# A change to a kernel

A Trainium2 kernel in Tile for eight cores. Each change is traced through the code before it is run; then its result is given, and at the end why.

## The inputs

From the reference program:

~~~python
kernel_name = 'mk_macaron_d1_jaxref_r8_658e68'
_drawn_inputs = setup_float32
def setup_float32(seed: int=0):
    np.random.seed(seed)
    _w = jnp.asarray
    def _L0_attn_setup():
        import jax, jax.numpy as jnp
        import numpy as np
        D_MODEL = 128
        N_HEADS = 16
        HEAD_DIM = D_MODEL // N_HEADS
        SCALE = HEAD_DIM ** (-0.5)
        def apply_rotary(x):
            seq_len = x.shape[-2]
            freqs = 10000.0 ** (jnp.arange(0, HEAD_DIM, 2.0, dtype=jnp.float32) / HEAD_DIM)
            t = jnp.arange(seq_len, dtype=jnp.float32)
            angles = t[:, None] * freqs[None, :]
            sin = jnp.sin(angles)[None, None]
            cos = jnp.cos(angles)[None, None]
            x1, x2 = (x[..., ::2], x[..., 1::2])
            return jnp.concatenate([x1 * cos - x2 * sin, x2 * cos + x1 * sin], axis=-1)
        key = jax.random.key(0)
        ks = jax.random.split(key, 5)
        B, T = (2, 256)
        std = D_MODEL ** (-0.5)
        return {'x': jax.random.normal(ks[0], (B, T, D_MODEL), dtype=jnp.float32), 'qkv_w': jax.random.normal(ks[1], (D_MODEL, 3 * D_MODEL), dtype=jnp.float32) * std, 'qkv_b': jnp.zeros((3 * D_MODEL,), dtype=jnp.float32), 'out_w': jax.random.normal(ks[2], (D_MODEL, D_MODEL), dtype=jnp.float32) * std, 'out_b': jnp.zeros((D_MODEL,), dtype=jnp.float32)}
    _L0_attn_in = _L0_attn_setup()
    def _L0_ffn_setup():
        import jax, jax.numpy as jnp
        import numpy as np
        B, T, C = (4, 256, 128)
        E, F, K = (8, 256, 2)
        key = jax.random.key(0)
        k0, k1, k2, k3 = jax.random.split(key, 4)
        s = lambda d: 1.0 / np.sqrt(d)
        x = jax.random.normal(k0, (B, T, C), dtype=jnp.float32)
        Wr = jax.random.normal(k1, (E, C), dtype=jnp.float32) * s(C)
        W1 = jax.random.normal(k2, (E, 2 * F, C), dtype=jnp.float32) * s(C)
        W2 = jax.random.normal(k3, (E, C, F), dtype=jnp.float32) * s(F)
        return {'x': x, 'Wr': Wr, 'W1': W1, 'W2': W2}
    _L0_ffn_in = _L0_ffn_setup()
    _d = {'L0_attn_x': _L0_attn_in['x'], 'L0_attn_qkv_w': _L0_attn_in['qkv_w'], 'L0_attn_qkv_b': _L0_attn_in['qkv_b'], 'L0_attn_out_w': _L0_attn_in['out_w'], 'L0_attn_out_b': _L0_attn_in['out_b'], 'L0_ffn_Wr': _L0_ffn_in['Wr'], 'L0_ffn_W1': _L0_ffn_in['W1'], 'L0_ffn_W2': _L0_ffn_in['W2']}
    _x0 = _d['L0_attn_x']
    _d['L0_attn_x'] = jax.random.normal(jax.random.fold_in(jax.random.key(0), 1), (4, 1024, 128), dtype=_x0.dtype)
    del _x0
    return _d
def setup_float32(seed=0):
    import zlib
    import numpy as np
    out = dict(_drawn_inputs(seed))
    spreads = {'L0_attn_qkv_b': (0.0, 0.1), 'L0_attn_out_b': (0.0, 0.1)}
    factors = {}
    for name, (base, spread) in spreads.items():
        noise = np.random.default_rng([zlib.crc32(name.encode()), seed]).standard_normal(out[name].shape)
        drawn = base * np.exp(spread * noise) if base else spread * noise
        out[name] = jnp.asarray(drawn.astype(out[name].dtype))
    for name, factor in factors.items():
        out[name] = (out[name] * factor).astype(out[name].dtype)
    return out
def setup_inputs():
    return {k: jnp.asarray(v).astype(jnp.bfloat16) for k, v in setup_float32(0).items()}
~~~

## The kernel

This version passes the check below. Parts that the changes do not touch are left out, as marked.

~~~python
from contextlib import ExitStack
import numpy as np
import ml_dtypes
import concourse.bass as bass
import concourse.tile as tile
from concourse import mybir
from concourse.mybir import EngineType
from concourse.libnrt import (
    TRN2_NUM_CORES_PER_NODE,
    PhysicalAddress,
    get_dma_mask_from_physical,
    logical_to_physical_core_id,
)
from concourse.kernels.custom_comms.operand import DstId, remote_transfer
AF = mybir.ActivationFunctionType
ALU = mybir.AluOpType
BF = mybir.dt.bfloat16
F32 = mybir.dt.float32
I32 = mybir.dt.int32
NODE = TRN2_NUM_CORES_PER_NODE
GROUP = [list(range(8))]
SCALE = 8.0 ** -0.5
SAFE = 64.0
def input_shard_spec():
    return {"L0_attn_x": (("core_a", "core_b"), "hbm", None)}
def host_consts():
    f32 = np.float32
    freqs = np.array([1.0, 10.0, 100.0, 1000.0], f32)
    t = np.arange(1024, dtype=f32)
    ang = (t[:, None] * freqs[None, :]).astype(f32).astype(np.float64)
    cos, sin = np.cos(ang), np.sin(ang)
    tab = np.zeros((2, 128, 2, 512), f32)
    for half in range(2):
        tok = half * 512 + (4 * np.arange(128)[None, :] + np.arange(4)[:, None]).reshape(-1)
        for p in range(128):
            s, i = (p % 8) // 4, p % 4
            tab[half, p, 0] = cos[tok, i]
            tab[half, p, 1] = sin[tok, i] * (-1.0 if s == 0 else 1.0)
    ident = np.eye(128).astype(ml_dtypes.bfloat16)
    mask = np.zeros((128, 16), f32)
    for p in range(128):
        mask[p, p // 8] = 1.0
    return tab, ident, mask
def phys_of(arm, rank):
    first = arm.logical - arm.logical % 8
    return logical_to_physical_core_id(first + rank, arm.node_id_4, trn_type="TRN2")
def kernel(tc, ins, outs):
    nc = tc.nc
    out = outs[0]
    x = ins["L0_attn_x"]
    qkv_w, qkv_b = ins["L0_attn_qkv_w"], ins["L0_attn_qkv_b"]
    out_w, out_b = ins["L0_attn_out_w"], ins["L0_attn_out_b"]
    wr, w1, w2 = ins["L0_ffn_Wr"], ins["L0_ffn_W1"], ins["L0_ffn_W2"]
    tab_np, ident_np, mask_np = host_consts()
    tab_d = nc.inline_tensor(tab_np, name="ropetab")
    ident_d = nc.inline_tensor(ident_np, name="ident")
    mask_d = nc.inline_tensor(mask_np, name="hmask")
    pid = nc.sync.partition_id()
    same = all(
        logical_to_physical_core_id(k, 0, trn_type="TRN2") == logical_to_physical_core_id(k, 1, trn_type="TRN2")
        for k in range(NODE)
    )
    n_arms = NODE if same else 4 * NODE
    QG = [(0, 0), (0, 1), (1, 0), (1, 1)]
    OG = [(0, 1), (1, 2), (3, 1)]
    with ExitStack() as st:
        cp = st.enter_context(tc.sbuf_pool(name="const", bufs=1))
        wp = st.enter_context(tc.sbuf_pool(name="work", bufs=2))
        cur = {}
        last_sil = []
        def psum_phase(a, b):
            if "st" in cur:
                cur["st"].close()
            cur["st"] = ExitStack()
            for tags in (a, b):
                pool = cur["st"].enter_context(tc.psum_pool(name="ps", bufs=1, reuse_waits="tile"))
                for tag, bufs in tags.items():
                    cur[tag] = (pool, bufs)
            cur["map"] = {}
            for tags in (a, b):
                for tag, bufs in tags.items():
                    if tag in "gc":
                        cur[tag][0].tile([128, 512], F32, name=tag, bufs=bufs)
        def slot(tag, shape, dt):
            tag = cur["map"].get(tag, tag)
            pool, bufs = cur[tag]
            return pool.tile(shape, dt, name=tag, bufs=bufs)
        def order(after, before):
            tc.add_manual_dep(
                after.ins, before.ins.name, mybir.DependencyInfo(mybir.DependencyClass.NoSync, mybir.DependencyReason.DATA)
            )
        def drain(gen):
            while True:
                try:
                    next(gen)
                except StopIteration as end:
                    return end.value
        yp = st.enter_context(tc.psum_pool(name="yp", bufs=1, reuse_waits="tile"))
        psum_phase({"g": 2, "c": 2}, {"v": 2})
        xb = cp.tile([128, 4, 128], BF, name="xb")
        nc.sync.dma_start(out=xb[:], in_=x[0].rearrange("(p t) c -> p t c", t=4))
        ident = cp.tile([128, 128], BF, name="ident")
        nc.scalar.dma_start(out=ident[:], in_=ident_d[:, :])
        wrn = cp.tile([8, 128], BF, name="wrn")
        nc.scalar.dma_start(out=wrn[:], in_=wr[:, :])
        w1T = [cp.tile([128, 2, 2, 2, 128], BF, name=f"w1T{k}") for k in range(4)]
        w2T = [cp.tile([128, 8, 128], BF, name=f"w2T{b}") for b in range(2)]
        w1f = w1.rearrange("e f c -> (e f) c")
        w2f = w2.rearrange("e c f -> (e c) f")
        def load_w1(k):
            nc.sync.dma_start_transpose(
                out=w1T[k][:].rearrange("p e v b f -> p (e v b f)"), in_=w1f[k * 1024 : (k + 1) * 1024, :]
            )
        def load_w2(b):
            nc.sync.dma_start_transpose(out=w2T[b][:].rearrange("p e c -> p (e c)"), in_=w2f[:, b * 128 : (b + 1) * 128])
        load_w1(0)
        load_w1(1)
        load_w1(2)
        load_w1(3)
        load_w2(0)
        load_w2(1)
        Qm = [cp.tile([128, 16, 256], BF, name=f"Qm{g}") for g in range(2)]
        for g in range(2):
            nc.gpsimd.memset(Qm[g][:].bitcast(F32), 0.0)
        wqkv = cp.tile([128, 384], BF, name="wqkv")
        nc.gpsimd.dma_start(out=wqkv[:], in_=qkv_w[:, :])
        brow = cp.tile([1, 512], BF, name="brow")
        nc.gpsimd.dma_start(out=brow[:, 0:384], in_=qkv_b[None, :])
        nc.gpsimd.dma_start(out=brow[:, 384:512], in_=out_b[None, :])
        tab = cp.tile([128, 2, 512], F32, name="tab")
        nc.sync.dma_start(out=tab[:], in_=tab_d[bass.ds(pid % 2, 1), :, :, :].rearrange("o p a n -> p (o a) n"))
        bvc = cp.tile([128, 1], BF, name="bvc")
        nc.sync.dma_start(out=bvc[:], in_=qkv_b[256:384].rearrange("(p o) -> p o", o=1))
        hmask = cp.tile([128, 16], F32, name="hmask")
        nc.gpsimd.dma_start(out=hmask[:], in_=mask_d[:, :])
        wo = cp.tile([128, 128], BF, name="wo")
        nc.gpsimd.dma_start(out=wo[:], in_=out_w[:, :])
        def w1s(e, v, b):
            return w1T[e // 2][:, e % 2, v, b, :]
        def w2s(e, b):
            return w2T[b][:, e, :]
        epst = cp.tile([128, 1], F32, name="epst")
        nc.vector.memset(epst[:], 1e-5)
        mhalf = cp.tile([128, 4], F32, name="mhalf")
        nc.vector.memset(mhalf[:], -0.5)
        onec = cp.tile([128, 1], BF, name="onec")
        nc.vector.memset(onec[:], 1.0)
        ones = cp.tile([1, 128], BF, name="ones")
        nc.vector.memset(ones[:], 1.0)
        zeros = cp.tile([128, 512], BF, name="zeros")
        nc.vector.memset(zeros[:], 0.0)
        wrT = cp.tile([128, 8], BF, name="wrT")
        x1 = [cp.tile([128, 2, 128], F32, name=f"x1_{g}") for g in range(2)]
        x2 = [cp.tile([128, 1, 128], F32, name=f"x2_{q}") for q in range(4)]
        res = [cp.tile([128, nt, 128], BF, name=f"res{o}") for o, (_, nt) in enumerate(OG)]
        gath = [cp.tile([128, 8, nt * 128], BF, name=f"gath{o}") for o, (_, nt) in enumerate(OG)]
        KT = [[cp.tile([128, 256], BF, name=f"KT{s}{g}") for g in range(2)] for s in range(2)]
        VA = [[cp.tile([128, 2, 16, 9], BF, name=f"VA{s}{g}") for g in range(2)] for s in range(2)]
        o_n = [cp.tile([128, 1, 128], BF, name=f"o_n{q}") for q in range(4)]
        for g in range(2):
            nc.gpsimd.memset(VA[0][g][:], 1.0)
        identq = cp.tile([128, 2, 128], BF, name="identq")
        def warm(k, tag, after=None, n=256):
            w = yp.tile([128, n], F32, name=tag)
            for _ in range(k):
                mm = nc.tensor.matmul(w[:], lhsT=zeros[:, 0:128], rhs=zeros[:, 0:n], start=True, stop=True)
                if after is not None:
                    order(mm, after)
            return mm
        def act_table(func, after):
            d = wp.tile([1, 1], F32, name="dummy")
            cur["table"] = nc.scalar.activation(d[:], after, func)
            return cur["table"]
        def rsqrt(var, nt, how, table=AF.Silu, after=None):
            r = wp.tile([128, nt], F32, name="rs_r")
            if how == "act":
                cur["sqrt"] = sq = nc.scalar.activation(r[:], var, AF.Sqrt, bias=epst[:], scale=1.0)
                if after is not None:
                    order(sq, after)
                act_table(table, r[0:1, 0:1])
                r2 = wp.tile([128, nt], F32, name="rs_r2")
                nc.vector.reciprocal(out=r2[:], in_=r[:])
                return r2
            cur["pow"] = nc.gpsimd.tensor_tensor(out=r[:], in0=var, in1=mhalf[:, 0:nt], op=ALU.pow)
            return r
        stats_pow = []
        for i in range(6):
            st_ = cp.tile([128, 2, 9], F32, name=f"stats_pow{i}")
            nc.gpsimd.memset(st_[:, :, 6:8], 0.0)
            nc.gpsimd.memset(st_[:, :, 8:9], 128e-5)
            stats_pow.append(st_)
        def layernorm_T(*args, **kw):
            return drain(layernorm_gen(*args, **kw))
        def layernorm_gen(src, nt, name, how, table=AF.Silu, after=None, keep=None):
            eps_stats = how == "pow"
            stats = stats_pow.pop(0) if eps_stats else wp.tile([128, nt, 6], F32, name="stats")
            width = 9 if eps_stats else 6
            mv = wp.tile([128, nt, 2], F32, name="mv")
            for t in range(nt):
                nc.vector.bn_stats(out=stats[:, t, 0:6], in_=src(t))
            for t in range(nt):
                cur["var"] = nc.vector.bn_aggr(out=mv[:, t, :], in_=stats[:, t, 0:width])
            r = rsqrt(mv[:, :, 1], nt, how, table, after)
            yield
            yield
            if nt == 1:
                yield
            if keep is not None:
                yield
            outs_ = []
            w = min(nt, 2)
            for g in range(nt // w):
                xn = wp.tile([128, w, 128], BF, name="xn")
                pt = slot("c", [128, w * 128], BF)
                for i in range(w):
                    t = w * g + i
                    cur["xn"] = nc.vector.tensor_scalar(
                        out=xn[:, i, :], in0=src(t), scalar1=mv[:, t, 0:1], scalar2=r[:, t : t + 1],
                        op0=ALU.subtract, op1=ALU.mult,
                    )
                    tr = nc.tensor.transpose(pt[:, i * 128 : (i + 1) * 128], xn[:, i, :], ident[:])
                    cur["firsttr" if i == 0 else "tr"] = tr
                    cur["tr3"] = tr
                    if "score" in cur:
                        order(tr, cur["score"])
                xnT = keep or wp.tile([128, w * 128], BF, name=f"xnT{name}", bufs=2)
                cur["xnT"] = nc.vector.tensor_copy(out=xnT[:], in_=pt[:])
                outs_.append(xnT)
            return outs_
        def router(xnTs, nt, dtype=BF):
            lg = slot("c", [128, nt, 8], F32)
            for t in range(nt):
                cur["lg"] = nc.tensor.matmul(
                    lg[:, t, :], lhsT=xnTs[t // 2][:, (t % 2) * 128 : (t % 2) * 128 + 128], rhs=wrT[:], start=True, stop=True
                )
            if "score" in cur:
                order(cur["lg"], cur["score"])
            top = wp.tile([128, nt, 8], F32, name="top")
            for t in range(nt):
                nc.vector.max(out=top[:, t, :], in_=lg[:, t, :])
            ssum = wp.tile([128, nt], F32, name="ssum")
            nc.vector.tensor_add(out=ssum[:], in0=top[:, :, 0], in1=top[:, :, 1])
            th = wp.tile([128, nt, 8], F32, name="th")
            nc.vector.scalar_tensor_tensor(
                out=th[:], in0=lg[:], scalar=2.0, in1=ssum[:, :, None].to_broadcast([128, nt, 8]),
                op0=ALU.mult, op1=ALU.subtract,
            )
            cur["tanh"] = nc.scalar.activation(th[:], th[:], AF.Tanh, scale=0.5)
            mask = wp.tile([128, nt, 8], F32, name="mask")
            if dtype == BF:
                nc.vector.tensor_tensor(out=mask[:], in0=lg[:], in1=top[:, :, 1:2].to_broadcast([128, nt, 8]), op=ALU.is_ge)
            else:
                cur["mask"] = nc.vector.tensor_scalar(
                    out=mask[:, 0], in0=lg[:, 0], scalar1=top[:, 0, 1:2], scalar2=0.25, op0=ALU.is_ge, op1=ALU.mult
                )
            rw = wp.tile([128, nt, 8], dtype, name="rw" if dtype == BF else "rwf", bufs=3)
            cur["rw"] = nc.vector.scalar_tensor_tensor(out=rw[:], in0=th[:], scalar=1.0, in1=mask[:], op0=ALU.add, op1=ALU.mult)
            if dtype == F32:
                cur["rwf"] = cur["rw"]
                rb = wp.tile([128, nt, 8], BF, name="rwb16")
                cur["rw"] = nc.vector.scalar_tensor_tensor(out=rb[:], in0=th[:], scalar=1.0, in1=mask[:], op0=ALU.add, op1=ALU.mult)
                return rw, rb
            return rw
        def start_y(nt, resid, ytag):
            n = nt * 128
            y = yp.tile([128, nt, 128], F32, name=ytag)
            if resid is not None:
                cur["ystart"] = nc.tensor.matmul(y[:], lhsT=ident[:], rhs=resid, start=True, stop=False, skip_group_check=True)
            else:
                cur["ystart"] = nc.tensor.matmul(
                    y[:].rearrange("p t c -> p (t c)"), lhsT=zeros[:, 0:128], rhs=zeros[:, 0:n], start=True, stop=False,
                    skip_group_check=True,
                )
            return y
        def scale_x(xnT, nt, rw, native, path, rtag, k, name="xs", after=None, keep=None):
            n = nt * 128
            epk = 512 // n
            xs = keep or wp.tile([128, epk, n], BF, name=f"{name}{k}")
# ... lines 279 to 291 left out
            else:
                rws = wp.tile([128, epk, n], BF, name="rws", bufs=4)
                cp_ = nc.scalar.copy(out=rws[:], in_=rwb[:])
                if after is not None and k > 0:
                    order(cp_, cur["sqrt"])
# ... lines 297 to 299 left out
        def gate_group(xnT, nt, g, name, after=None, tag="g"):
            epg, n = 2 // nt, nt * 128
            gp = slot(tag, [128, epg, 2, n], F32)
            for i in range(epg):
                for b in range(2):
                    cur["gate"] = mm = nc.tensor.matmul(
                        gp[:, i, b, :], lhsT=w1s(epg * g + i, 1, b), rhs=xnT[:], start=True, stop=True
                    )
                    if after is not None:
                        order(mm, after)
            sil = wp.tile([128, epg, 2, n], BF, name=f"{name}{g}", bufs=1)
            last_sil.append(nc.scalar.activation(sil[:], gp[:], AF.Silu))
            return sil
        def val_group(xs, nt, g, sil, path, spare=None, after=None):
            epg, n = 2 // nt, nt * 128
            epk = 4 // nt
            vp = yp.tile([128, epg, 2, n], F32, name=spare) if spare == "y" else slot(spare or "v", [128, epg, 2, n], F32)
            for i in range(epg):
                e = epg * g + i
                for b in range(2):
                    cur["val"] = nc.tensor.matmul(vp[:, i, b, :], lhsT=w1s(e, 0, b), rhs=xs[e // epk][:, e % epk, :], start=True, stop=True)
                    if after is not None:
                        order(cur["val"], after)
            act = wp.tile([128, epg, 2, n], BF, name="actg", bufs=8)
            if path == "dve":
                cur["act"] = nc.vector.tensor_mul(out=act[:], in0=vp[:], in1=sil[:])
            else:
                vs = wp.tile([128, epg, 2, n], BF, name="vs", bufs=8)
                cur["vs"] = nc.scalar.copy(out=vs[:], in_=vp[:])
                eng = nc.gpsimd if path == "pool" else nc.vector
                cur["act"] = eng.tensor_mul(out=act[:], in0=vs[:], in1=sil[:])
            return act
        def down_group(y, nt, g, act, last=False, after=None):
            epg = 2 // nt
            for i in range(epg):
                e = epg * g + i
                for b in range(2):
                    for t in range(nt):
                        cur["down"] = nc.tensor.matmul(
                            y[:, t, :], lhsT=act[:, i, b, t * 128 : (t + 1) * 128], rhs=w2s(e, b),
                            start=False, stop=(last and b == 1), skip_group_check=True,
                        )
                        if after is not None:
                            order(cur["down"], after)
        def ffn_units(xnT, nt, xs, y):
            n = nt * 128
            epk = 512 // n
            def hidden(e, bs):
# ... lines 348 to 353 left out
                act = wp.tile([128, nb, n], BF, name="act", bufs=4)
                sil = wp.tile([128, nb, n], BF, name="sil", bufs=4)
                tg = wp.tile([128, nb, n], F32, name="tg", bufs=4)
# ... lines 357 to 360 left out
            def down(e, bs, act):
                for i, b in enumerate(bs):
                    for t in range(nt):
                        nc.tensor.matmul(
                            y[:, t, :], lhsT=act[:, i, t * 128 : (t + 1) * 128], rhs=w2s(e, b),
                            start=False, stop=(e == 7 and b == 1), skip_group_check=True,
                        )
# ... lines 368 to 390 left out
        wab = cp.tile([128, 2, 2, 16, 2, 4], BF, name="wab")
        bab = cp.tile([128, 4], F32, name="bab")
        browp = cp.tile([1, 2, 2, 16, 2, 4], BF, name="browp")
        def prep_qkv():
            for j in range(2):
                src = wqkv[:, 128 * j : 128 * j + 128].rearrange("c (h i s) -> c h s i", i=4, s=2)
                nc.gpsimd.tensor_copy(out=wab[:, j, 0], in_=src)
                for s in range(2):
                    nc.gpsimd.tensor_copy(out=wab[:, j, 1, :, s, :], in_=src[:, :, 1 - s, :])
        def prep_brow(after):
            for j in range(2):
                src = brow[:, 128 * j : 128 * j + 128].rearrange("c (h i s) -> c h s i", i=4, s=2)
                order(nc.gpsimd.tensor_copy(out=browp[:, j, 0], in_=src), after)
                for s in range(2):
                    order(nc.gpsimd.tensor_copy(out=browp[:, j, 1, :, s, :], in_=src[:, :, 1 - s, :]), after)
        def prep_bias():
            pb = slot("c", [128, 4], F32)
            for j in range(4):
                mm = nc.tensor.matmul(
                    pb[:, j : j + 1], lhsT=browp[:, j // 2, j % 2].rearrange("c h s i -> c (h s i)"), rhs=ones[0:1, 0:1],
                    start=True, stop=True,
                )
                order(mm, pe["last"])
            return nc.vector.tensor_copy(out=bab[:], in_=pb[:])
        bb = cp.tile([128, 128], F32, name="bb")
        def prep_out_bias():
            pb = slot("c", [128, 128], F32)
            for k, (lhsT, rhs) in enumerate([(bvc[:].to_broadcast([128, 128]), wo[:]), (ones[:], brow[:, 384:512])]):
                mm = nc.tensor.matmul(pb[:], lhsT=lhsT, rhs=rhs, start=(k == 0), stop=(k == 1))
                order(mm, pe["last"])
            cur["bb"] = nc.scalar.copy(out=bb[:], in_=pb[:])
        def residual(grp, y):
            cur["x1"] = nc.vector.tensor_tensor(
                out=x1[grp][:], in0=y[:], in1=bb[:, None, :].to_broadcast([128, 2, 128]), op=ALU.add
            )
        qrs = [cp.tile([128, 256], BF, name=f"qr{g}") for g in range(2)]
        def mask_q(grp, heads):
            for h in heads:
                cur["masked"] = nc.vector.tensor_scalar(
                    out=Qm[grp][:, h, :], in0=qrs[grp][:], scalar1=hmask[:, h : h + 1], scalar2=None, op0=ALU.mult
                )
        def spread_q(grp, heads):
            for h in heads:
                nc.sync.dma_start(out=Qm[grp][8 * h : 8 * h + 8, h, :], in_=qrs[grp][8 * h : 8 * h + 8, :])
        def qkv(grp, y):
# ... lines 436 to 444 left out
            def values():
                vps = slot("c", [128, 2, 128], F32)
                for t in range(2):
                    cur["vmm"] = nc.tensor.matmul(
                        vps[:, t, :], lhsT=layer[:, t * 128 : (t + 1) * 128], rhs=wqkv[:, 256:384], start=True, stop=True
                    )
                copy = nc.scalar.copy if grp == 0 else nc.vector.tensor_copy
                cur["va"] = copy(out=VA[0][grp][:, :, :, 0:8], in_=vps[:].rearrange("p t (h d) -> p t h d", d=8))
            for j in (1, 0):
                pp = slot("c", [128, 2, 256], F32)
# ... lines 455 to 459 left out
                for k in range(2):
                    tt = wp.tile([128, 256], F32, name=f"ab{k}")
# ... lines 462 to 507 left out
        def collect(grps):
            return tc.collective(
                replica_groups=GROUP, shared_outs=[gath[o][:] for o in grps], sems=len(grps), alternate_barrier_sems=True
            )
        def gather(cc, grp, sem):
            gt = gath[grp]
            for arm in tc.SwitchCoreId([mybir.EngineType.Pool], n=n_arms):
                r = arm.logical % 8
                dst = phys_of(arm, 0)
                pa = PhysicalAddress.from_phys(dst)
                mask = get_dma_mask_from_physical(arm.pa.phys, dst)
                bits = [b for b in range(16) if mask >> b & 1]
                use = sum(1 << b for b in bits[:8])
                cc.remote_dma_fused([
                    remote_transfer(
                        dst_ids=[DstId(rid=pa.rid, pnc=pa.pnc)], dma_engine_mask=use, remote_sem=sem.sem,
                        src=res[grp][:].rearrange("p t c -> p (t c)"), dst=gt[:, r, :],
                    )
                ])
                if r == 0:
                    cc.wait_inc(sem, 64, acquire=[gt[:]])
        accs = {}
        def start_acc(q, nt):
            acc = yp.tile([128, nt, 16, 9], F32, name="a")
            mm = nc.tensor.matmul(
                acc[:].rearrange("p q h d -> p (q h d)"), lhsT=zeros[:, 0:128], rhs=zeros[:, 0 : nt * 144],
                start=True, stop=False, skip_group_check=True,
            )
            order(mm, cur["score"])
            for t in range(nt):
                accs[q + t] = (acc, t)
        def attn_chunks(q, nt, blocks):
            return [(q, nt, kts, h, 8 // len(kts) // nt, last) for (kts, last) in blocks for h in range(0, 16, 8 // len(kts) // nt)]
        def scores(ch):
            q, nt, kts, h, nh, last = ch
            grp, t0 = QG[q]
            n = nt * 128
            sp = slot("s", [128, len(kts), nh, n], F32)
            for k, (s, kg, kt) in enumerate(kts):
                cur["score"] = nc.tensor.matmul(
                    sp[:, k, :, :], lhsT=KT[s][kg][:, kt * 128 : kt * 128 + 128],
                    rhs=Qm[grp][:, h : h + nh, t0 * 128 : t0 * 128 + n], start=True, stop=True,
                )
            return sp
        def expo(sp):
            p = wp.tile([128, 1024], BF, name="p", bufs=4)
            cur["exp"] = nc.scalar.activation(p[:], sp[:].rearrange("p k i n -> p (k i n)"), AF.Exp, scale=SCALE)
            return p
        def pv(ch, p):
            q, nt, kts, h0, nh, last = ch
            for i in range(nh):
                h = h0 + i
                for k, (s, kg, kt) in enumerate(kts):
                    for qt in range(nt):
                        c = ((nh * k + i) * nt + qt) * 128
                        cur["pv"] = nc.tensor.matmul(
                            accs[q + qt][0][:, accs[q + qt][1], h, :], lhsT=p[:, c : c + 128],
                            rhs=VA[s][kg][:, kt, h, :], start=False, stop=(last and k == len(kts) - 1), skip_group_check=True,
                        )
        normed = set()
        def normalise(q):
            normed.add(q)
            acc, t = accs[q]
            a = acc[:, t]
            rc = wp.tile([128, 16], F32, name="rc")
            nc.vector.reciprocal(out=rc[:], in_=a[:, :, 8])
            last = nc.vector.tensor_mul(
                out=o_n[q][:].rearrange("p q (h d) -> p (q h) d", d=8), in0=a[:, :, 0:8],
                in1=rc[:, :, None].to_broadcast([128, 16, 8]),
            )
            return last
# ... lines 579 to 592 left out
        def out_proj(q):
            drain(out_proj_gen(q))
        def out_proj_gen(q):
# ... lines 596 to 601 left out
            oT = wp.tile([128, nt * 128], BF, name="oT")
# ... lines 603 to 613 left out
        xnT_keep = {q: cp.tile([128, 128], BF, name=f"xnT_keep{q}") for q in (1, 2)}
        xs_keep = {q: [cp.tile([128, 4, 128], BF, name=f"xs_keep{q}{k}") for k in range(2)] for q in (1, 2)}
        vs_keep = {q: [cp.tile([128, 2, 2, 128], BF, name=f"vs_keep{q}{g}") for g in range(4)] for q in (1, 2)}
        x2_keep = cp.tile([128, 2, 128], F32, name="x2_keep")
        ident32 = cp.tile([128, 128], F32, name="ident32")
# ... lines 619 to 649 left out
        def back(q, ytag, ys):
            box = []
            yield from front_half(q, False, box)
            while q > len(done):
                yield
            yield from ffn_bg(box[0], 1, box[1], ytag, ys)
        def add_res(o, q, y, t=0):
            return nc.vector.tensor_add(out=res[o][:, t : t + 1, :], in0=y, in1=x2[q][:])
        flag = cp.tile([1, 1], I32, name="flag")
        def check_scores():
            bd = cp.tile([128, 16, 8], BF, name="bd")
            first = nc.vector.tensor_copy(out=bd[:], in_=hmask[:, :, None].to_broadcast([128, 16, 8]))
            order(first, cur["qr"])
            am = cp.tile([128, 6], F32, name="am")
# ... lines 664 to 669 left out
            mx = cp.tile([128, 2], F32, name="mx")
            nc.vector.tensor_reduce(out=mx[:, 0:1], in_=am[:, 0:4], axis=mybir.AxisListType.X, op=ALU.max)
            nc.vector.tensor_reduce(out=mx[:, 1:2], in_=am[:, 4:6], axis=mybir.AxisListType.X, op=ALU.max)
            sq = cp.tile([128, 2], BF, name="sq")
# ... lines 674 to 677 left out
            nr = cp.tile([128, 2], F32, name="nr")
            nc.vector.tensor_copy(out=nr[:], in_=nrm[:])
            ok = cp.tile([128, 1], BF, name="ok")
# ... lines 681 to 688 left out
        o_max = [cp.tile([128, 32, 8], BF, name=f"o_max{g}") for g in range(2)]
        def attention_with_max():
            keys = [(s_, kg) for s_ in range(2) for kg in range(2)]
            for g in range(2):
                qv = Qm[g][:].rearrange("p h (t n) -> p (h t) n", t=2)
                with tc.For_i(0, 32) as i:
# ... lines 695 to 697 left out
                    m2 = wp.tile([128, 2], F32, name="half_max")
# ... lines 699 to 702 left out
                    m = wp.tile([128, 1], F32, name="row_max")
                    nc.vector.tensor_reduce(out=m[:], in_=m2[:], axis=mybir.AxisListType.X, op=ALU.max)
                    nm = wp.tile([128, 1], F32, name="neg_max")
                    nc.vector.tensor_scalar(out=nm[:], in0=m[:], scalar1=-SCALE, scalar2=None, op0=ALU.mult)
                    p = wp.tile([128, 2, 512], BF, name="p_max")
# ... lines 708 to 713 left out
                    pT = wp.tile([128, 1024], BF, name="pT")
                    nc.vector.tensor_copy(out=pT[:], in_=pt[:])
                    acc = yp.tile([128, 9], F32, name="y")
# ... lines 717 to 723 left out
                    rc = wp.tile([128, 1], F32, name="rc_max")
# ... lines 725 to 730 left out
        def guard(ss):
            nc.gpsimd.tensor_copy(out=ident32[:], in_=ident[:])
            safe = nc.values_load(flag[0:1, 0:1], engines=engines, min_val=0, max_val=128)
            with tc.If(safe < 128, preferred_fallthrough_block=False):
                attention_with_max()
                for g in range(2):
                    for t in range(2):
                        oc = wp.tile([128, 128], BF, name="oc")
# ... lines 739 to 744 left out
                        oT = wp.tile([128, 128], BF, name="oT_max")
# ... lines 746 to 763 left out
                out=identq[:, i, :], in0=ident[:], scalar1=0.25 / (1 + i), scalar2=None, op0=ALU.mult
            )
            order(scaled_ident, cur["xnT"])
        pt = slot("c", [128, 8], BF)
        nc.tensor.transpose(pt[:], wrn[:], ident[0:8, 0:8])
        nc.vector.tensor_copy(out=wrT[:], in_=pt[:])
        plain1 = [[xn1[g][:, None, :].to_broadcast([128, 2, 256])] * 4 for g in range(2)]
        pe = {"last": None}
        acts, sils = [{}, {}], [{}, {}]
        def gates(grp, g):
            sils[grp][g] = gate_group(xn1[grp], 2, g, "silAB"[0:3] + "AB"[grp], pe["last"])
            pe["last"] = cur["gate"]
        def vals(grp, g, path, spare=None):
            acts[grp][g] = val_group(plain1[grp], 2, g, sils[grp][g], path, spare, pe["last"])
            pe["last"] = cur["val"]
        def pair_downs(hs, e0, tag, after):
            ye = slot(tag, [128, 2, 2, 128], F32)
            for i in range(2):
                for t in range(2):
                    for b in range(2):
                        cur["down"] = nc.tensor.matmul(
                            ye[:, i, t, :], lhsT=hs[i](b, t), rhs=w2s(e0 + i, b), start=(b == 0), stop=(b == 1),
                            skip_group_check=True,
                        )
                        order(cur["down"], after)
            return ye
        def native(act):
            return [lambda b, t, i=i: act[i][:, 0, b, t * 128 : (t + 1) * 128] for i in range(2)]
        def rw_pair(grp, e0, n):
            return rw1[:, 2 * grp : 2 * grp + 2, e0 : e0 + n].rearrange("p t e -> p e t")[:, :, :, None].to_broadcast([128, n, 2, 128])
        def scale_dve(ye, grp, k, i0=0, n=2):
            ys = wp.tile([128, n, 2, 128], BF, name=f"ys{grp}{k}{i0}", bufs=1)
            cur["ys"] = nc.vector.tensor_tensor(out=ys[:], in0=ye[:, i0 : i0 + n], in1=rw_pair(grp, 2 * k + i0, n), op=ALU.mult)
            cur["ysap"] = ys[:]
            return [ys[:, i] for i in range(n)]
        def scale_act(ye, grp, k, i0=0, n=2):
            res_ = []
            for i in range(i0, i0 + n):
                ys = wp.tile([128, 2, 128], BF, name=f"ysa{grp}{k}{i}", bufs=1)
                for t in range(2):
                    e = 2 * k + i
                    nc.scalar.activation(ys[:, t, :], ye[:, i, t, :], AF.Copy, scale=rwf1[:, 2 * grp + t, e : e + 1])
                res_.append(ys[:])
            return res_
        def combine1(y, yss, tanh, last, after):
            for j, ys in enumerate(yss):
                cur["comb"] = nc.tensor.matmul(
                    y[:], lhsT=identq[:, 1 if tanh else 0, :], rhs=ys, start=False, stop=(last and j == len(yss) - 1),
                    skip_group_check=True,
                )
                order(cur["comb"], after)
        gates(0, 0)
        gates(0, 1)
        rw1 = router(xn1, 4)
        rwf1 = cp.tile([128, 4, 8], F32, name="rwf1")
        nc.vector.tensor_copy(out=rwf1[:], in_=rw1[:])
        ye, ysl = {}, []
        def downsA(k):
            ye[k] = pair_downs(native([acts[0][2 * k], acts[0][2 * k + 1]]), 2 * k, "ccvv"[k], pe["last"])
            pe["last"] = cur["down"]
        def valsA(g):
            vals(0, g, "pool" if g in (1, 3) else "dve", "y" if g in (2, 5) else None)
            if g == 3:
                prep_brow(cur["act"])
                return cur["vs"]
        for g in range(2, 8):
            for v in {2: [0], 3: [1, 2]}.get(g, [g - 1]):
                vs3 = valsA(v) or None
            gates(0, g)
            if g == 4:
                order(vs3, last_sil[-1])
        valsA(7)
        yA = start_y(2, xb[:, 0:2, :], "a")
        order(cur["ystart"], pe["last"])
        for k in range(4):
            downsA(k)
        ysl = [scale_act(ye[0], 0, 0), scale_dve(ye[1], 0, 1), scale_act(ye[2], 0, 2), scale_dve(ye[3], 0, 3)]
        def combineA(k):
            combine1(yA, ysl[k], False, k == 3, pe["last"])
            pe["last"] = cur["comb"]
        combineA(0)
        combineA(1)
        gates(1, 0)
        combineA(2)
        combineA(3)
        gates(1, 1)
        last_comb = pe["last"]
        for g in range(2):
            nc.gpsimd.tensor_copy(out=KT[1][g][0:1, 0:1], in_=acts[0][3][0:1, 0, 0, 0:1])
        last_comb = pe["last"]
        vals(1, 0, "dve")
        actB = [cur["act"]]
        for g in (2, 3):
            gates(1, g)
        prep_out_bias()
        vals(1, 1, "pool")
        bias = prep_bias()
        actB.append(cur["act"])
        for g in (4, 5):
            gates(1, g)
        drain(qkv(0, yA))
        exchange(0)
        order(cur["firsttr"], pe["last"])
        order(actB[0], cur["var"])
        order(cur["xn"], actB[0])
        order(bias, cur["xnT"])
        tr2, v2, masked, pow2 = cur["tr"], cur["vmm"], cur["masked"], cur["pow"]
        pe["last"] = tr2
        for g in (2, 3):
            vals(1, g, "pool")
            actB.append(cur["act"])
        pe["last"] = cur["qk"]
        for g in (6, 7):
            gates(1, g)
            order(last_sil[-1], cur["vs"])
        order(act_table(AF.Exp, epst[0:1, 0:1]), last_sil[-1])
        order(cur["va"], cur["table"])
        for m in actB[1:]:
            order(m, pow2)
        ysB = []
        for k in range(2):
            ye = pair_downs(native([acts[1][2 * k], acts[1][2 * k + 1]]), 2 * k, "v", v2)
            scale_dve(ye, 1, k)
            ysB.append(cur["ysap"])
            order(cur["ys"], masked)
        pair_sum = wp.tile([128, 2, 2, 128], BF, name="pair_sum", bufs=1)
        nc.gpsimd.tensor_tensor(out=pair_sum[:], in0=ysB[0], in1=ysB[1], op=ALU.add)
        def front1():
            yB = yp.tile([128, 2, 128], F32, name="y")
            for g in range(4, 8):
                pe["last"] = cur["score"]
                vals(1, g, "dve", "m")
                yield
            ye = pair_downs(native([acts[1][4], acts[1][5]]), 4, "m", cur["score"])
            scale_dve(ye, 1, 2)
            both = wp.tile([128, 2, 2, 128], BF, name="both", bufs=1)
            nc.vector.tensor_tensor(out=both[:], in0=pair_sum[:], in1=cur["ysap"], op=ALU.add)
            yield
            ye = pair_downs(native([acts[1][6], acts[1][7]]), 6, "m", cur["score"])
            ys = scale_dve(ye, 1, 3)
            yield
            order(
                nc.tensor.matmul(yB[:], lhsT=ident[:], rhs=xb[:, 2:4, :], start=True, stop=False, skip_group_check=True),
                cur["score"],
            )
            combine1(yB, [both[:, i] for i in range(2)], False, False, cur["score"])
            yield
            combine1(yB, ys, False, True, cur["score"])
            yield
            yield from qkv(1, yB)
            exchange(1)
            yield
        def kts(*blocks):
            return [(s, kg, kt) for s, kg in blocks for kt in range(2)]
        psum_phase({"s": 2}, {"m": 2})
        cur["map"] = {"c": "m", "v": "m"}
        every = [(kts((0, 0), (0, 1)), False), (kts((1, 0), (1, 1)), True)]
        chunks = attn_chunks(0, 2, [(kts((0, 0)), False), (kts((1, 0)), False)])
        nF = len(chunks)
        chunks += attn_chunks(0, 1, [(kts((0, 1)), False), (kts((1, 1)), True)])
        chunks += attn_chunks(1, 1, [(kts((0, 1), (1, 1)), True)])
        for q in (2, 3):
            chunks += attn_chunks(q, 1, every)
        bg, chk = front1(), check_scores()
        def later(q):
            box = []
            yield from back(q, "y", box)
            add_res(0, q, box[0][:])
            with collect([0]) as cc:
                gather(cc, 0, cc.sems[0])
            done.append(q)
        kept = []
        def last_kept():
            yield from front_half(2, True, [])
            kept.append(2)
        b0, b1, b2 = later(0), front_half(1, True, []), last_kept()
        def gens(i):
            if i < nF - 2:
                return [bg]
            if i < nF + 8:
                return [chk, chk]
            active = [b0, b1, b2] if i % 2 or i > nF + 40 or i < nF + 22 else [b0, b2]
            return active if i < nF + 44 or i == nF + 47 or not kept else active + [keep_warm()]
        def keep_warm():
            w = slot("m", [128, 256], F32)
            for _ in range(2):
                nc.tensor.matmul(w[:], lhsT=zeros[:, 0:128], rhs=zeros[:, 0:256], start=True, stop=True)
            yield
        def check(ss):
            drain(chk)
            guard(ss)
        p = run_attention(
            chunks, gens, {nF - 2: lambda: drain(bg)},
            {nF + 5: check, **{i: (lambda ss, q=q: normalise(q)) for q, i in enumerate((nF + 7, nF + 15, nF + 31))}},
        )
        for b in (b0, b1, b2):
            drain(b)
        order(act_table(AF.Silu, epst[0:1, 0:1]), cur["exp"])
        normalise(3)
        psum_phase({"g": 2, "c": 2}, {"v": 2})
        last_pv = cur["pv"]
        order_T = [(2, 0), (2, 1), (1, 0), (1, 1), (2, 2), (2, 3), (1, 2), (1, 3)]
        cur["gate"] = last_pv
        silT = [gate_group(xnT_keep[q], 1, g, f"silT{q}", cur["gate"]) for q, g in order_T[:2]]
        yT = yp.tile([128, 2, 128], F32, name="y")
        def start_yT(i, after):
            mm = nc.tensor.matmul(
                yT[:, i, :], lhsT=ident32[:], rhs=x2_keep[:, i, :], start=(i == 0), stop=False, skip_group_check=True
            )
            order(mm, after)
            return mm
        proj3 = out_proj_gen(3)
        ystart = start_yT(0, cur["gate"])
        next(proj3)
        order(cur["otr"], ystart)
        ystart = start_yT(1, cur["otr"])
        drain(proj3)
        order(cur["proj"], ystart)
        cur["gate"] = cur["proj"]
        for n in range(2, 8):
            q, g = order_T[n]
            silT.append(gate_group(xnT_keep[q], 1, g, f"silT{q}", cur["gate"], "ggvvggvv"[n]))
            if n == 6:
                gate6 = cur["gate"]
        last_gate = cur["gate"]
        (xnT,) = layernorm_T(lambda t: x2[3][:, t, :], 1, "3", "pow")
        var3, pow3 = cur["var"], cur["pow"]
        actT = []
        for n, (q, g) in enumerate(order_T):
            act = wp.tile([128, 1, 2, 2, 128], BF, name=f"actT{n}")[:, 0]
            eng = nc.gpsimd if n in (0, 3) else nc.vector
            m = eng.tensor_mul(out=act[:], in0=vs_keep[q][g][:], in1=silT[n][:])
            if n in (1, 2):
                order(m, var3)
                order(cur["xn"], m)
            elif n == 3:
                order(m, pow3)
            elif n == 0:
                order(pow3, m)
            elif n == 4:
                order(m, cur["xn"])
                order(cur["xnT"], m)
            else:
                order(m, cur["xnT"])
            actT.append(act)
        lastT = m
        def down_t(n, after, last=False):
            q, g = order_T[n]
            down_group(yT[:, q - 1 : q, :], 1, g, actT[n], last, after)
        down_t(0, gate6)
        order(cur["tr3"], cur["down"])
        order(cur["tr3"], last_gate)
        for n in (1, 2):
            down_t(n, cur["tr3"])
        down_t(4, cur["down"])
        sil = [gate_group(xnT, 1, 0, "silC", cur["down"])]
        rw, rw16 = router([xnT], 1, F32)
        order(cur["lg"], cur["gate"])
        down_t(3, cur["lg"])
        sil.append(gate_group(xnT, 1, 1, "silC", cur["down"]))
        y = yp.tile([128, 128], F32, name="a")
        yE = {}
        plain = [xnT[:, None, :].to_broadcast([128, 4, 128])] * 2
        def combine(g):
            for e in (2 * g, 2 * g + 1):
                mm = nc.tensor.matmul(
                    y[:], lhsT=ident[:], rhs=ysb[g][:, e % 2, :], start=(e == 0), stop=(e == 5), skip_group_check=True
                )
                order(mm, cur["down"])
            cur["comb"] = mm
        ysb = [wp.tile([128, 2, 128], BF, name=f"ysb{g}") for g in range(4)]
        acts, mul = {}, {}
        def val_c(g, xs=plain, after=None):
            acts[g] = val_group(xs, 1, g, sil[g], "pool" if g == 1 else "dve", None, after)
            mul[g] = cur["act"]
        last_mask, rw_ops = cur["mask"], (cur["rwf"], cur["rw"])
        val_c(0, plain, cur["gate"])
        val_c(1, plain, cur["val"])
        down_t(5, cur["val"])
        sil.append(gate_group(xnT, 1, 2, "silC", cur["down"]))
        order(last_sil[-1], cur["vs"])
        down_t(6, cur["gate"])
        order(lastT, last_mask)
        for m in rw_ops:
            order(m, lastT)
            order(mul[0], m)
        rwb = slot("c", [128, 2, 128], F32)
        xs3 = wp.tile([128, 4, 128], BF, name="xs3")
        for i in range(2):
            rwmm = nc.tensor.matmul(
                rwb[:, i, :], lhsT=rw16[:, 0, 6 + i : 7 + i].to_broadcast([128, 128]), rhs=ident[:], start=True, stop=True
            )
            order(rwmm, cur["down"])
        sil.append(gate_group(xnT, 1, 3, "silC", rwmm))
        scaled = nc.vector.tensor_tensor(
            out=xs3[:, 2:4, :], in0=rwb[:], in1=xnT[:, None, :].to_broadcast([128, 2, 128]), op=ALU.mult
        )
        val_c(2, plain, cur["gate"])
        cur["down"] = cur["val"]
        def down_c(g):
            yE[g] = slot("ccg"[g], [128, 2, 128], F32)
            for i in range(2):
                for b in range(2):
                    mm = nc.tensor.matmul(
                        yE[g][:, i, :], lhsT=acts[g][:, i, b, :], rhs=w2s(2 * g + i, b), start=(b == 0), stop=(b == 1),
                        skip_group_check=True,
                    )
                    order(mm, cur["down"])
            cur["down"] = mm
            if g == 2:
                ys = nc.vector.tensor_tensor(
                    out=ysb[g][:], in0=yE[g][:], in1=rw[:, 0, 4:6][:, :, None].to_broadcast([128, 2, 128]), op=ALU.mult
                )
                order(ys, mul[3])
                return
            for i in range(2):
                cur["ysb"] = nc.scalar.activation(ysb[g][:, i, :], yE[g][:, i, :], AF.Copy, scale=rw[:, 0, 2 * g + i : 2 * g + i + 1])
        down_c(0)
        val_c(3, [None, xs3], cur["down"])
        down_t(7, cur["val"], True)
        res1 = nc.scalar.copy(out=res[1][:], in_=yT[:])
        order(res1, cur["ysb"])
        cc = st.enter_context(collect([1, 2]))
        gather(cc, 1, cc.sems[0])
        down_c(1)
        down_c(2)
        combine(0)
        for i in range(2):
            for b in range(2):
                cur["down"] = nc.tensor.matmul(
                    y[:], lhsT=acts[3][:, i, b, :], rhs=w2s(6 + i, b), start=False, stop=False, skip_group_check=True
                )
        combine(1)
        combine(2)
        add_res(2, 3, y[:, None, :])
        gather(cc, 2, cc.sems[1])
        cur["st"].close()
        ov = out.rearrange("b (h p t) c -> p (b h) (t c)", h=2, t=4)
        with tc.If(pid == 0):
            for o, (q, nt) in enumerate(OG):
                store = nc.sync.dma_start(out=ov[:, :, q * 128 : (q + nt) * 128], in_=gath[o][:])
                if o == 1:
                    tc.add_manual_dep(
                        store.ins, cur["comb"].ins.name, mybir.DependencyInfo(mybir.DependencyClass.Sync, mybir.DependencyReason.DATA)
                    )
~~~

## The check

Each version is built for the chip and then run in the instruction-level simulator with its race detector on. The run must end, and the outputs must be finite and agree with the reference within bounds. A version can fail by a data race, a semaphore race, a deadlock, NaN or inf, wrong values, a read of memory that it has not written, or a refusal by the build. The simulator fills memory that was never written with NaN and refuses most reads of bytes that still belong to an earlier tile. Tile gives a tile its slot at its first write; tiles of one tag take their slots in the order in which the code first writes them, while other ready work may be reordered; a deadlock over slots is found when the kernel is built.

## Change 1, to the kernel above

~~~diff
--- before.py
+++ after.py
@@ -62,7 +62,7 @@
     )
     n_arms = NODE if same else 4 * NODE
     QG = [(0, 0), (0, 1), (1, 0), (1, 1)]
-    OG = [(0, 1), (1, 2), (3, 1)]
+    OG = [(0, 1), (1, 1), (2, 2)]
     with ExitStack() as st:
         cp = st.enter_context(tc.sbuf_pool(name="const", bufs=1))
         wp = st.enter_context(tc.sbuf_pool(name="work", bufs=2))
@@ -962,7 +962,7 @@
         normalise(3)
         psum_phase({"g": 2, "c": 2}, {"v": 2})
         last_pv = cur["pv"]
-        order_T = [(2, 0), (2, 1), (1, 0), (1, 1), (2, 2), (2, 3), (1, 2), (1, 3)]
+        order_T = [(1, 0), (1, 1), (2, 0), (2, 1), (1, 2), (1, 3), (2, 2), (2, 3)]
         cur["gate"] = last_pv
         silT = [gate_group(xnT_keep[q], 1, g, f"silT{q}", cur["gate"]) for q, g in order_T[:2]]
         yT = yp.tile([128, 2, 128], F32, name="y")
@@ -1039,7 +1039,7 @@
         last_mask, rw_ops = cur["mask"], (cur["rwf"], cur["rw"])
         val_c(0, plain, cur["gate"])
         val_c(1, plain, cur["val"])
-        down_t(5, cur["val"])
+        down_t(5, cur["val"], True)
         sil.append(gate_group(xnT, 1, 2, "silC", cur["down"]))
         order(last_sil[-1], cur["vs"])
         down_t(6, cur["gate"])
@@ -1081,7 +1081,9 @@
         down_c(0)
         val_c(3, [None, xs3], cur["down"])
         down_t(7, cur["val"], True)
-        res1 = nc.scalar.copy(out=res[1][:], in_=yT[:])
+        res1 = nc.scalar.copy(out=res[1][:, 0, :], in_=yT[:, 0, :])
+        order(res1, last_sil[-1])
+        res1 = nc.scalar.copy(out=res[2][:, 0, :], in_=yT[:, 1, :])
         order(res1, cur["ysb"])
         cc = st.enter_context(collect([1, 2]))
         gather(cc, 1, cc.sems[0])
@@ -1095,7 +1097,7 @@
                 )
         combine(1)
         combine(2)
-        add_res(2, 3, y[:, None, :])
+        add_res(2, 3, y[:, None, :], 1)
         gather(cc, 2, cc.sems[1])
         cur["st"].close()
         ov = out.rearrange("b (h p t) c -> p (b h) (t c)", h=2, t=4)
~~~

### Trace

1. The diff, in order.
 - `OG` becomes `[(0, 1), (1, 1), (2, 2)]`. It sets the shapes of `res[o]`, `gath[o]` and the column ranges of the final stores.
 - `order_T` swaps q=1 and q=2 in every place. It picks `xnT_keep[q]`, tag `silT{q}{g}`, `vs_keep[q][g]` and the half of `yT`.
 - `down_t(5, ...)` gains `last=True`, which sets stop flags.
 - One copy of `yT` becomes two: half 0 into `res[1]`, half 1 into `res[2][:, 0, :]`, with a new `order` after `last_sil[-1]`.
 - `add_res(2, 3, ..., 1)` writes column tile 1 of `res[2]`.

2. Shapes. `res` is now [128,1,128], [128,1,128], [128,2,128] in BF16: 256 + 256 + 512 B per partition, against 256 + 512 + 256 before. `gath` is 2048 + 2048 + 4096 B. The totals are equal, so no space question arises.

3. Does each output tile reach its place? `down_t` writes `yT[:, q - 1 : q, :]`, so q=1 is half 0 and q=2 is half 1, matching `x2_keep[:, i, :]`, which seeds half i. `res[1]` gets q=1. `res[2]` gets q=2 in tile 0 and q=3 in tile 1 from `res[o][:, t : t + 1, :]` with t=1. The stores take `ov` columns 0:128, 128:256 and 256:512. All 512 are covered once, q=3 at 384:512.

4. Is anything read from `res[2]` before it is whole? Tile 0 is written by the ScalarE copy, tile 1 by the VectorE add, both before `gather(cc, 2, ...)` in the code. Its source is `res[grp][:]`, so Tile tracks both writers. `gather(cc, 1, ...)` needs only `res[1]`, fully written by the first copy.

5. Do the semaphore counts change? Each sender uses `bits[:8]`, eight engines; eight senders give 64 on each semaphore, whatever the byte count. `wait_inc(sem, 64, ...)` still matches. The two gathers keep separate `cc.sems[0]` and `cc.sems[1]`, and their order is unchanged.

6. The order of accumulation. `order_T` is now n=0 (1,0), 1 (1,1), 2 (2,0), 3 (2,1), 4 (1,2), 5 (1,3), 6 (2,2), 7 (2,3). Calls run 0, 1, 2, 4, 3, 5, 6, 7. For q=1 that is 0, 1, 4, 5; for q=2 it is 2, 3, 6, 7. All eight groups come once, and 5 and 7 are the last of their halves.

7. Does the stop in `down_t(5)` spoil the bank for 6 and 7? `stop=(last and b == 1)` fires at i=0 and again at i=1. The Trainium skill's PSUM page states that `last_mm` behaves as no flag, with bits staying set. The calls also carry `skip_group_check=True`. Sums in half 1 go on.

8. The seed. `start_yT(0, ...)` has start=True and clears the whole bank's bits. `start_yT(1, ...)` follows through `order(cur["otr"], ystart)` and its own order after `cur["otr"]`, and overwrites half 1. `down_t(0, gate6)`, which now hits half 0, comes after `cur["proj"]` and the gates, hence after both seeds.

9. Inputs of the swapped groups: `xnT_keep`, `vs_keep` and `x2_keep` are const tiles for both q. Their writers are inside front_half, left out, but `for b in (b0, b1, b2): drain(b)` issues them all before this part. Each `silT{q}{g}` tag is written once with bufs=1, and `actT{n}` goes by n. PSUM tags "ggvvggvv" also go by n, so slot order is the same.

10. A bank conflict: could the first copy read half 0 while the PE writes half 1 in 6 and 7? Both halves lie in one bank (1024 B), so overlap would be a collision. The copy stands after `down_t(7, cur["val"], True)` in the code and touches the same tile `yT`; Tile serializes two engines on one bank of a tensor even for disjoint columns. The copy therefore waits for group 7.

11. Does that wait close a cycle? The first copy is ordered after silC3 and waits for `down_t(7)`. That needs `val_c(3)`, whose "v" slot is freed by the last reader of an earlier `val_c`: the multiply of `val_c(0)` or `val_c(2)`, or the `vs` copy of `val_c(1)`, itself before silC2 by `order(last_sil[-1], cur["vs"])`. It also needs `down_c(0)` matmuls, not their ScalarE readers. Nothing upstream waits on the copy. The second copy keeps the old order after `cur["ysb"]`.

12. Operands: both copies are [128,128] FP32 PSUM to BF16 SBUF on ScalarE, which is legal. `add_res` is [128,1,128] on all three operands.

13. Forecast: no fault found. The riskiest new access is the read of `yT[:, 0, :]` beside writes to `yT[:, 1, :]`; its place after `down_t(7, cur["val"], True)`, with same-bank serialization, closes it. The version should pass.

Verdict before the run: it passes the check (chance of passing: 90 in 100).

### Result

The version passed the check.

## Why change 1 passed

A near version read memory that it had not written, or went out of bounds:

~~~text
concourse.bass_interp.WorkerFailure: Worker process crashed during simulation: 1 (exit code 1), 3 (exit code 1), 4 (exit code 1), 5 (exit code 1), 6 (exit code 1)
Worker 1 raised RuntimeError: Attempt to read data for sbuf tensor res2_167 (id: 37) accessed memory that's partially uninitialized
(The other workers' errors are in this exception's `raised`, and on stderr.)
~~~

From that version to this one:

~~~diff
--- before.py
+++ after.py
@@ -1040,5 +1040,5 @@
         val_c(0, plain, cur["gate"])
         val_c(1, plain, cur["val"])
-        down_t(5, cur["val"])
+        down_t(5, cur["val"], True)
         sil.append(gate_group(xnT, 1, 2, "silC", cur["down"]))
         order(last_sil[-1], cur["vs"])
@@ -1098,5 +1098,5 @@
         combine(1)
         combine(2)
-        add_res(2, 3, y[:, None, :])
+        add_res(2, 3, y[:, None, :], 1)
         gather(cc, 2, cc.sems[1])
         cur["st"].close()
~~~

With `OG` ending in `(2, 2)`, `res[2]` is a [128, 2, 128] tile filled by two writers. Tile 0 comes from `nc.scalar.copy(out=res[2][:, 0, :], in_=yT[:, 1, :])`. Tile 1 must come from `add_res(2, 3, y[:, None, :], 1)`, because `add_res` writes `res[o][:, t : t + 1, :]` and its default is t=0. Then `gather(cc, 2, cc.sems[1])` sends the whole of `res[grp][:]`.

The near version lacks two edits: the stop argument of `down_t(5, ...)` and the final `1`. Without the `1`, the VectorE add lands on tile 0, over the q=2 result, and tile 1 (256 bytes per partition) has no writer. The message fits: it names `res2_167` as "partially uninitialized". That the reader is the remote send of `res[2]` is likely; the message does not name the instruction.

The rule, that a read of never-written bytes is refused, comes from the check; the missing bytes follow from the code. A stop flag writes no data, and the PSUM page says `last_mm` has no observable effect on hardware, so the other edit cannot explain the message.

In the kernel before the change, `OG` ended in `(3, 1)`, so `res[2]` had one tile and t=0 filled it.

The trace in hindsight. The forecast was right. Steps 3 and 4 decided it: they take `res[2]` tile by tile, with t=1 for q=3, and find both writers ahead of the gather. Step 13 names a different access as riskiest, the read of `yT[:, 0, :]`.

Step 5 agrees with what is printed: eight engines from `bits[:8]` times eight senders give the announced 64. Every announced count is waited for by the end of the kernel, and the kernel before the change passed with 64 for groups of one tile and of two tiles, so the count does not follow the bytes. The changed lines leave `wait_inc(sem, 64, ...)` alone.

Step 9 rests on the left-out `front_half`. The pass settles the doubt of step 10 for the simulator only; a deadlock over slots, as in step 11, would have been found when the kernel was built.

To carry over. When a result buffer is regrouped so that two instructions fill it, check that the writers' tile indices, defaults included, cover every tile that the send of the whole buffer reads.
